# Pacing the Pool engine's embedding-row gathers with small filler instructions

A Trainium2 kernel in raw Bass, reviewed for correctness before it was run.

## The reference

~~~python
import numpy as np
import jax
import jax.numpy as jnp
def _softmax(x, axis=-1):
    return jax.nn.softmax(x, axis=axis)
def _gelu(x):
    return jax.nn.gelu(x, approximate=True)
def _silu(x):
    return jax.nn.silu(x)
def _sigmoid(x):
    return jax.nn.sigmoid(x)
def _layernorm(x, axis=-1, eps=1e-05):
    m = jnp.mean(x, axis=axis, keepdims=True)
    v = jnp.var(x, axis=axis, keepdims=True)
    return (x - m) / jnp.sqrt(v + eps)
def _scatter_add(tgt, idx, src, axis=0):
    return tgt.at[idx].add(src)
def _segment_sum(src, seg, n):
    return jax.ops.segment_sum(src, seg, n)
kernel_name = 'mk_dlrm_tower_d1_rec_r8_d3a3b1'
def setup_inputs(seed: int=0):
    np.random.seed(seed)
    _w = jnp.asarray
    def _rec_inputs():
        import jax
        import jax.numpy as jnp
        _tk = jax.random.key(seed)
        ids = jnp.stack([jax.random.randint(jax.random.fold_in(_tk, 200 + f), (512,), 0, v, jnp.int32) for f, v in enumerate([12500, 12500, 125000, 12500, 1000, 12500, 1000, 1250, 1250, 12500, 1250, 1000, 12500, 1000, 1250, 1250, 12500, 1000, 12500, 1250, 1000, 1250, 1250, 1250, 1250, 1000])], axis=1)
        tbl_0 = 0.05 * jax.random.normal(jax.random.fold_in(_tk, 500 + 0), (12500, 128), jnp.float32)
        tbl_1 = 0.05 * jax.random.normal(jax.random.fold_in(_tk, 500 + 1), (12500, 128), jnp.float32)
        tbl_2 = 0.05 * jax.random.normal(jax.random.fold_in(_tk, 500 + 2), (125000, 128), jnp.float32)
        tbl_3 = 0.05 * jax.random.normal(jax.random.fold_in(_tk, 500 + 3), (12500, 128), jnp.float32)
        tbl_4 = 0.05 * jax.random.normal(jax.random.fold_in(_tk, 500 + 4), (1000, 128), jnp.float32)
        tbl_5 = 0.05 * jax.random.normal(jax.random.fold_in(_tk, 500 + 5), (12500, 128), jnp.float32)
        tbl_6 = 0.05 * jax.random.normal(jax.random.fold_in(_tk, 500 + 6), (1000, 128), jnp.float32)
        tbl_7 = 0.05 * jax.random.normal(jax.random.fold_in(_tk, 500 + 7), (1250, 128), jnp.float32)
        tbl_8 = 0.05 * jax.random.normal(jax.random.fold_in(_tk, 500 + 8), (1250, 128), jnp.float32)
        tbl_9 = 0.05 * jax.random.normal(jax.random.fold_in(_tk, 500 + 9), (12500, 128), jnp.float32)
        tbl_10 = 0.05 * jax.random.normal(jax.random.fold_in(_tk, 500 + 10), (1250, 128), jnp.float32)
        tbl_11 = 0.05 * jax.random.normal(jax.random.fold_in(_tk, 500 + 11), (1000, 128), jnp.float32)
        tbl_12 = 0.05 * jax.random.normal(jax.random.fold_in(_tk, 500 + 12), (12500, 128), jnp.float32)
        tbl_13 = 0.05 * jax.random.normal(jax.random.fold_in(_tk, 500 + 13), (1000, 128), jnp.float32)
        tbl_14 = 0.05 * jax.random.normal(jax.random.fold_in(_tk, 500 + 14), (1250, 128), jnp.float32)
        tbl_15 = 0.05 * jax.random.normal(jax.random.fold_in(_tk, 500 + 15), (1250, 128), jnp.float32)
        tbl_16 = 0.05 * jax.random.normal(jax.random.fold_in(_tk, 500 + 16), (12500, 128), jnp.float32)
        tbl_17 = 0.05 * jax.random.normal(jax.random.fold_in(_tk, 500 + 17), (1000, 128), jnp.float32)
        tbl_18 = 0.05 * jax.random.normal(jax.random.fold_in(_tk, 500 + 18), (12500, 128), jnp.float32)
        tbl_19 = 0.05 * jax.random.normal(jax.random.fold_in(_tk, 500 + 19), (1250, 128), jnp.float32)
        tbl_20 = 0.05 * jax.random.normal(jax.random.fold_in(_tk, 500 + 20), (1000, 128), jnp.float32)
        tbl_21 = 0.05 * jax.random.normal(jax.random.fold_in(_tk, 500 + 21), (1250, 128), jnp.float32)
        tbl_22 = 0.05 * jax.random.normal(jax.random.fold_in(_tk, 500 + 22), (1250, 128), jnp.float32)
        tbl_23 = 0.05 * jax.random.normal(jax.random.fold_in(_tk, 500 + 23), (1250, 128), jnp.float32)
        tbl_24 = 0.05 * jax.random.normal(jax.random.fold_in(_tk, 500 + 24), (1250, 128), jnp.float32)
        tbl_25 = 0.05 * jax.random.normal(jax.random.fold_in(_tk, 500 + 25), (1000, 128), jnp.float32)
        _rk = jax.random.fold_in(_tk, 7)
        r_dense_features = -0.000292821 + 1.00034 * jax.random.normal(jax.random.fold_in(_rk, 101), (512, 128), jnp.float32)
        W_top1 = 0.0405887 * jax.random.normal(jax.random.fold_in(_tk, 801), (607, 512), jnp.float32)
        W_top2 = 0.0441942 * jax.random.normal(jax.random.fold_in(_tk, 802), (512, 256), jnp.float32)
        W_top3 = 0.0625 * jax.random.normal(jax.random.fold_in(_tk, 803), (256, 1), jnp.float32)
        b_top1 = jnp.zeros((512,), jnp.float32)
        b_top2 = jnp.zeros((256,), jnp.float32)
        return (r_dense_features, ids, tbl_0, tbl_1, tbl_2, tbl_3, tbl_4, tbl_5, tbl_6, tbl_7, tbl_8, tbl_9, tbl_10, tbl_11, tbl_12, tbl_13, tbl_14, tbl_15, tbl_16, tbl_17, tbl_18, tbl_19, tbl_20, tbl_21, tbl_22, tbl_23, tbl_24, tbl_25, W_top1, b_top1, W_top2, b_top2, W_top3)
    r_dense_features, ids, tbl_0, tbl_1, tbl_2, tbl_3, tbl_4, tbl_5, tbl_6, tbl_7, tbl_8, tbl_9, tbl_10, tbl_11, tbl_12, tbl_13, tbl_14, tbl_15, tbl_16, tbl_17, tbl_18, tbl_19, tbl_20, tbl_21, tbl_22, tbl_23, tbl_24, tbl_25, W_top1, b_top1, W_top2, b_top2, W_top3 = _rec_inputs()
    def _L0_rec_setup():
        import jax, jax.numpy as jnp
        import numpy as np
        F = 26
        _TRIU_I, _TRIU_J = np.triu_indices(F + 1, k=1)
        key = jax.random.key(seed)
        k1, k2 = jax.random.split(key)
        B, D = (4096, 128)
        dense_features = jax.random.normal(k1, (B, D), dtype=jnp.float32)
        sparse_features = jax.random.normal(k2, (B, F, D), dtype=jnp.float32)
        return {'dense_features': dense_features, 'sparse_features': sparse_features}
    _L0_rec_all = _L0_rec_setup()
    _L0_rec_in = {k: v for k, v in _L0_rec_all.items() if k in ()}
    del _L0_rec_all
    return {'r_dense_features': r_dense_features, 'ids': ids, 'tbl_0': tbl_0, 'tbl_1': tbl_1, 'tbl_2': tbl_2, 'tbl_3': tbl_3, 'tbl_4': tbl_4, 'tbl_5': tbl_5, 'tbl_6': tbl_6, 'tbl_7': tbl_7, 'tbl_8': tbl_8, 'tbl_9': tbl_9, 'tbl_10': tbl_10, 'tbl_11': tbl_11, 'tbl_12': tbl_12, 'tbl_13': tbl_13, 'tbl_14': tbl_14, 'tbl_15': tbl_15, 'tbl_16': tbl_16, 'tbl_17': tbl_17, 'tbl_18': tbl_18, 'tbl_19': tbl_19, 'tbl_20': tbl_20, 'tbl_21': tbl_21, 'tbl_22': tbl_22, 'tbl_23': tbl_23, 'tbl_24': tbl_24, 'tbl_25': tbl_25, 'W_top1': W_top1, 'b_top1': b_top1, 'W_top2': W_top2, 'b_top2': b_top2, 'W_top3': W_top3}
def reference(r_dense_features, ids, tbl_0, tbl_1, tbl_2, tbl_3, tbl_4, tbl_5, tbl_6, tbl_7, tbl_8, tbl_9, tbl_10, tbl_11, tbl_12, tbl_13, tbl_14, tbl_15, tbl_16, tbl_17, tbl_18, tbl_19, tbl_20, tbl_21, tbl_22, tbl_23, tbl_24, tbl_25, W_top1, b_top1, W_top2, b_top2, W_top3):
    import jax
    import jax.numpy as jnp
    def _L0_rec_ref(dense_features, sparse_features):
        import jax, jax.numpy as jnp
        import numpy as np
        F = 26
        _TRIU_I, _TRIU_J = np.triu_indices(F + 1, k=1)
        combined = jnp.concatenate([dense_features[:, None, :], sparse_features], axis=1)
        interactions = jnp.einsum('bfd,bgd->bfg', combined, combined)
        interactions_flat = interactions[:, _TRIU_I, _TRIU_J]
        return jnp.concatenate([dense_features, interactions_flat], axis=1)
    e = jnp.stack([tbl_0[ids[:, 0]], tbl_1[ids[:, 1]], tbl_2[ids[:, 2]], tbl_3[ids[:, 3]], tbl_4[ids[:, 4]], tbl_5[ids[:, 5]], tbl_6[ids[:, 6]], tbl_7[ids[:, 7]], tbl_8[ids[:, 8]], tbl_9[ids[:, 9]], tbl_10[ids[:, 10]], tbl_11[ids[:, 11]], tbl_12[ids[:, 12]], tbl_13[ids[:, 13]], tbl_14[ids[:, 14]], tbl_15[ids[:, 15]], tbl_16[ids[:, 16]], tbl_17[ids[:, 17]], tbl_18[ids[:, 18]], tbl_19[ids[:, 19]], tbl_20[ids[:, 20]], tbl_21[ids[:, 21]], tbl_22[ids[:, 22]], tbl_23[ids[:, 23]], tbl_24[ids[:, 24]], tbl_25[ids[:, 25]]], axis=1)
    z = _L0_rec_ref(r_dense_features, e)
    z = z.reshape(z.shape[0], -1)
    h = jnp.concatenate([z, r_dense_features], axis=1)
    h = jnp.maximum(h @ W_top1 + b_top1, 0.0)
    h = jnp.maximum(h @ W_top2 + b_top2, 0.0)
    y = h @ W_top3
    return y
_drawn_inputs = setup_inputs
def setup_inputs(seed=0):
    import zlib
    import numpy as np
    out = dict(_drawn_inputs(seed))
    spreads = {'b_top1': (0.0, 0.1), 'b_top2': (0.0, 0.1)}
    factors = {}
    for name, (base, spread) in spreads.items():
        noise = np.random.default_rng([zlib.crc32(name.encode()), seed]).standard_normal(out[name].shape)
        drawn = base * np.exp(spread * noise) if base else spread * noise
        out[name] = jnp.asarray(drawn.astype(out[name].dtype))
    for name, factor in factors.items():
        out[name] = (out[name] * factor).astype(out[name].dtype)
    return out
~~~

## The kernel before

This version passed the check below.

~~~python
import concourse.bass as bass
from concourse import mybir
from contextlib import ExitStack
N_TABLES = 26
NF = N_TABLES + 1
B, D = 512, 128
P = 128
TILES = B // P
H1, H2 = 512, 256
ROWS = [12500, 12500, 125000, 12500, 1000, 12500, 1000, 1250, 1250, 12500, 1250, 1000, 12500, 1000, 1250, 1250,
        12500, 1000, 12500, 1250, 1000, 1250, 1250, 1250, 1250, 1000]
SMALL = [4, 7, 6, 11, 13, 17, 20, 25, 8, 10]
GATHERED = [t for t in range(N_TABLES) if t not in SMALL]
TP_ROWS = 125
SPREAD = TP_ROWS // 16 * 16
MAX_CHUNKS = max(ROWS[t] for t in SMALL) // TP_ROWS
ORDER = [0] + [t + 1 for t in GATHERED] + [t + 1 for t in SMALL]
POS_GATHERED, POS_SMALL = 1, 1 + len(GATHERED)
GROUPS = [(t, f, min(f + 4, len(GATHERED))) for t in range(TILES) for f in range(0, len(GATHERED), 4)]
GROUPS_BEFORE = [sum(g[0] < t for g in GROUPS) for t in range(TILES + 1)]
DIAGS = (NF - 1) // 2
PAIRS = DIAGS * NF
CHUNKS = 3
CHUNK = PAIRS // CHUNKS
SQ = 32
SPAN = NF + DIAGS
HALF = B // (2 * TILES)
UNITS = B // HALF
BATCHES = [(t * P, P) for t in range(TILES)]
def pair_rows():
    rows = []
    for d in range(1, DIAGS + 1):
        for f in range(NF):
            i, j = sorted((ORDER[f], ORDER[(f + d) % NF]))
            rows.append(D + i * NF - i * (i + 1) // 2 + (j - i - 1))
    return rows
def dlrm_tower(nc, ids, ids_small, dense, tables, w_dense, w_pairs, b1, w2, b2, w3, ident_src, rownum_src, out):
    fp32, fp32r, i16, i32, u32 = (mybir.dt.float32, mybir.dt.float32r, mybir.dt.int16, mybir.dt.int32,
                                  mybir.dt.uint32)
    ALU, ACT = mybir.AluOpType, mybir.ActivationFunctionType
    K = len(SMALL)
    NG = len(GATHERED)
    RAWS, SPLITS, HOTS, ACT_HOTS = 5, 4, 5, 2
    LOOKS = [(0, 1), (1, 2)] + [(k, k + 2) for k in range(2, K, 2)]
    FIRST_PARTS = [(0, 2), (2, 4), (4, 8)]
    ROW_TILES = 2
    HALVED = (1, 2, 3)
    WARM_UPS = 13
    WEIGHT_LOADS = 6
    ID_LOADS = [(0, 1), (1, 2), (2, 4), (4, 6), (6, K)]
    with ExitStack() as ctx:
        def sb(name, shape, dt=fp32):
            return ctx.enter_context(nc.sbuf_tensor(name, shape, dt))
        def ps(name, shape):
            return ctx.enter_context(nc.psum_tensor(name, shape, fp32))
        def sem(name):
            return ctx.enter_context(nc.semaphore(name))
        idx = sb("idx", [P, TILES, N_TABLES], i32)
        ident = sb("ident", [P, P])
        rownum = sb("rownum", [P, 2 * MAX_CHUNKS])
        ids_rep = sb("ids_rep", [P, K, B], i16)
        raw = sb("raw", [P, RAWS, MAX_CHUNKS * D])
        hi = sb("hi", [TP_ROWS, SPLITS, MAX_CHUNKS * D], fp32r)
        lo = sb("lo", [TP_ROWS, SPLITS, MAX_CHUNKS * D], fp32r)
        hot = sb("hot", [TP_ROWS, HOTS, 2 * B], fp32r)
        act_hot = sb("act_hot", [TP_ROWS, ACT_HOTS, 2 * B], fp32r)
        distance = sb("distance", [TP_ROWS, 2 * B])
        rows = sb("rows", [P, ROW_TILES, NG, D])
        dense_sb = sb("dense_sb", [P, TILES, D])
        dense_t = sb("dense_t", [D, B])
        feat = sb("feat", [D, B, SQ])
        pairs = sb("pairs", [P, 2, CHUNKS, P])
        wds = sb("wds", [P, H1])
        b2_sb = sb("b2_sb", [P, H2 // P])
        w3_sb = sb("w3_sb", [P, H2 // P])
        y = sb("y", [1, B])
        warm = sb("warm", [P, 4 * P], mybir.dt.bfloat16)
        SLOT = (K - RAWS) % RAWS
        spent = raw[:, SLOT:SLOT + 2, :].rearrange("p s n -> p (s n)")
        wp = spent[0:CHUNK + 1, 0:CHUNKS * H1].rearrange("p (c n) -> p c n", c=CHUNKS)
        wd = spent[:, CHUNKS * H1:(CHUNKS + 2) * H1].rearrange("p (a n) -> p a n", a=2)
        w2_sb = raw[:, (SLOT + 2) % RAWS, 0:H1 // P * H2].rearrange("p (k n) -> p k n", k=H1 // P)
        h2 = raw[:, (SLOT + 2) % RAWS, H1 // P * H2:H1 // P * H2 + H2]
        gram_t = raw[:, (SLOT + 3) % RAWS, :]
        pairs_s = raw[:, (SLOT + 4) % RAWS, 0:2 * PAIRS].rearrange("p (a n) -> p a n", a=2)
        h1 = raw[:, (SLOT + 4) % RAWS, 2 * PAIRS:2 * PAIRS + H1]
        turn_ps = ps("turn_ps", [P, 2, 4 * P])
        gram_a = ps("gram_a", [P, SQ * SQ])
        gram_b = ps("gram_b", [P, SQ * SQ])
        mlp_ps = ps("mlp_ps", [P, 2, 4 * P])
        gram_ps = [gram_a, gram_b]
        idx_in = sem("idx_in")
        const_in = sem("const_in")
        dense_in = sem("dense_in")
        weights_in = sem("weights_in")
        rownum_in = sem("rownum_in")
        ids_in = [sem(f"ids_in{i}") for i in range(len(ID_LOADS))]
        low_in = sem("low_in")
        first_in = sem("first_in")
        part_in = [sem(f"part_in{i}") for i in range(len(FIRST_PARTS) + 2 * len(HALVED))]
        table_in = [sem(f"table_in{k}") for k in range(K)]
        rows_in = [sem(f"rows_in{n}") for n in range(len(GROUPS))]
        hi_done = sem("hi_done")
        lo_done = sem("lo_done")
        hot_done = sem("hot_done")
        hot_used = sem("hot_used")
        distance_done = sem("distance_done")
        act_hot_done = sem("act_hot_done")
        act_hot_used = sem("act_hot_used")
        look_out = sem("look_out")
        turn_done = sem("turn_done")
        turn_out = sem("turn_out")
        dense_out = sem("dense_out")
        warm_cleared = sem("warm_cleared")
        ones_done = sem("ones_done")
        wsum_done = sem("wsum_done")
        gram_done = sem("gram_done")
        gram_half = sem("gram_half")
        gram_out = sem("gram_out")
        picked = sem("picked")
        picked_act = sem("picked_act")
        last_turn = sem("last_turn")
        chunk_act, chunk_dve = sem("chunk_act"), sem("chunk_dve")
        gaps_done = sem("gaps_done")
        h1_act, h1_dve = sem("h1_act"), sem("h1_dve")
        h2_act, h2_dve = sem("h2_act"), sem("h2_dve")
        h1_done, h1_out = sem("h1_done"), sem("h1_out")
        h2_done, h2_out = sem("h2_done"), sem("h2_out")
        y_done, y_out = sem("y_done"), sem("y_out")
        stored = sem("stored")
        def chunks(k):
            return ROWS[SMALL[k]] // TP_ROWS
        def parts(k):
            if k == 0:
                return [(c0 * D, c1 * D) for c0, c1 in FIRST_PARTS]
            w = chunks(k) * D
            return [(0, w // 2), (w // 2, w)] if k in HALVED else [(0, w)]
        def loads_of(k):
            return [i for i, (k0, k1) in enumerate(ID_LOADS) if k0 <= k < k1][0]
        LAST_PAIR = (K - 1) // 2
        def look_banks(pair):
            return gram_ps[(LAST_PAIR - pair + 1) % 2]
        LOOK_COPIES = LAST_PAIR + 2
        PARTS = [(k, i) for k in range(2) for i in range(len(parts(k)))]
        PARTS += [(2, 0), (3, 0), (2, 1), (3, 1)] + [(k, 0) for k in range(4, K)]
        SPLIT = {part: n + 1 for n, part in enumerate(PARTS)}
        def last_split(k):
            return max(SPLIT[k, i] for i in range(len(parts(k))))
        def ids_of(k0, k1):
            return ids_rep[0:TP_ROWS, k0:k1, :].rearrange("p k b -> p (k b)")
        def row_column(k, c):
            return MAX_CHUNKS + c if chunks(k) == MAX_CHUNKS else c
        def skewed_gram(first, end):
            whole = gram_t[:, :]
            return bass.AP(whole.tensor, whole.offset + SQ + (SQ + 1) * first,
                           [whole.ap[0], [SQ, DIAGS], [SQ + 1, end - first]])
        def picked_pairs(u, first, end):
            return pairs_s[:, u % 2, :].rearrange("p (d f) -> p d f", f=NF)[:, :, first:end]
        def own_columns(turned):
            return bass.AP(turned.tensor, turned.offset, [*turned.ap[:-1], [2 * SQ, 2], [2, SQ // 2], [SQ + 1, 2]])
        def units_of(q):
            b0, n = BATCHES[q]
            return range(b0 // HALF, (b0 + n) // HALF)
        def batch_of(u):
            return [q for q in range(len(BATCHES)) if u in units_of(q)][0]
        N_LOOKS = len(LOOKS)
        ACT_CHUNKS = [2 if chunks(k0) == MAX_CHUNKS else 1 for k0, k1 in LOOKS]
        DVE_CHUNKS = [chunks(k0) - ACT_CHUNKS[u] for u, (k0, k1) in enumerate(LOOKS)]
        HOTS_BEFORE = [sum(DVE_CHUNKS[:u]) for u in range(N_LOOKS + 1)]
        ACT_HOTS_BEFORE = [sum(ACT_CHUNKS[:u]) for u in range(N_LOOKS + 1)]
        def look_of(k):
            return [u for u, (k0, k1) in enumerate(LOOKS) if k0 <= k < k1][0]
        EARLY = [[], [0], [1], [2], [3, 4], [5, 6]]
        DENSE_AFTER = 3
        GRAM_PIECES = 1
        H1_PIECES = H1 // P
        last_u = UNITS - 1
        last_q = len(BATCHES) - 1
        group = sum(len(e) for e in EARLY)
        def rows_until(end):
            nonlocal group
            steps = [("rows", n) for n in range(group, end)]
            group = max(group, end)
            return steps
        def gram_pieces(u, first, end):
            return [("gram", (u, i)) for i in range(first, end)]
        def hidden1_pieces(q, first, end):
            return [("hidden1", (q, m)) for m in range(first, end)]
        STEPS = [("dense", 0), ("dense", 1)] + gram_pieces(0, 0, 1) + gram_pieces(1, 0, 1) + rows_until(8)
        STEPS += gram_pieces(2, 0, 1) + [("pairs", 0), ("pairs", 1)] + gram_pieces(3, 0, 1) + rows_until(9)
        STEPS += hidden1_pieces(0, 0, 2) + [("pairs", 2)] + rows_until(10) + hidden1_pieces(0, 2, 3)
        STEPS += [("pairs", 3)] + rows_until(11) + hidden1_pieces(0, 3, 4) + hidden1_pieces(1, 0, 2)
        STEPS += [("hidden2", 0)] + hidden1_pieces(1, 2, 3) + rows_until(12) + hidden1_pieces(1, 3, 4)
        STEPS += [("output", 0)] + gram_pieces(4, 0, 1) + gram_pieces(5, 0, 1)
        STEPS += [("hidden2", 1), ("dense", 2), ("output", 1), ("pairs", 4), ("pairs", 5)] + rows_until(14)
        STEPS += hidden1_pieces(2, 0, 4) + rows_until(15) + [("hidden2", 2)] + rows_until(16)
        STEPS += gram_pieces(6, 0, 1) + gram_pieces(7, 0, 1)
        STEPS += [("pairs", 6), ("output", 2), ("pick", 7), ("last_dense", 3), ("pairs", 7), ("finish", 3)]
        JOBS = []
        for u in range(N_LOOKS):
            JOBS += [("turn_dense", 0)] * (u == DENSE_AFTER) + [("rows", n) for n in EARLY[u]]
        JOBS += [step for step in STEPS if step[0] in ("rows", "pairs")]
        JOB = {job: i for i, job in enumerate(JOBS)}
        wide_ps = [mlp_ps[:, last_q % 2, 0:P], gram_a[:, 0:P], gram_a[:, 4 * P:5 * P],
                   turn_ps[:, (JOB["pairs", last_u] + 1) % 2, 0:P]]
        def own_row(q, c):
            return pairs[0:CHUNK, q % 2, c, P - HALF:P].rearrange("p (j s e) -> p j s e", j=2, e=2)
        last_places = [turn_ps[0:CHUNK, JOB["pairs", last_u] % 2, 0:P], gram_b[0:CHUNK, 0:P], gram_b[0:CHUNK, 4 * P:5 * P]]
        block = ctx.enter_context(nc.Block())
        @block.sync
        def _(sp):
            def load_ids(i):
                k0, k1 = ID_LOADS[i]
                row = ids_small[k0:k1, :].rearrange("(a k) b -> a (k b)", a=1)
                sp.dma_start(ids_rep[:, k0:k1, :].rearrange("p k b -> p (k b)"),
                             row.to_broadcast([P, (k1 - k0) * B])).then_inc(ids_in[i], 16)
            def source(k):
                return tables[SMALL[k]].rearrange("(p c) d -> p (c d)", c=chunks(k))
            def load_low(k):
                end = chunks(k) * D
                sp.dma_start(raw[SPREAD:TP_ROWS, k, 0:end], source(k)[SPREAD:TP_ROWS]).then_inc(first_in if k == 0 else low_in, 16)
            def load_part(k, i):
                w0, w1 = parts(k)[i]
                landed = first_in if (k, i) == (0, 0) else part_in[SPLIT[k, i] - 1]
                sp.dma_start(raw[0:SPREAD, k, w0:w1], source(k)[0:SPREAD, w0:w1]).then_inc(landed, 16)
                if k >= 2:
                    sp.dma_start(raw[SPREAD:TP_ROWS, k, w0:w1],
                                 source(k)[SPREAD:TP_ROWS, w0:w1]).then_inc(landed, 16)
            def load_table(k):
                end = chunks(k) * D
                sp.dma_start(raw[0:SPREAD, k % RAWS, 0:end], source(k)[0:SPREAD]).then_inc(table_in[k], 16)
                sp.dma_start(raw[SPREAD:TP_ROWS, k % RAWS, 0:end], source(k)[SPREAD:TP_ROWS]).then_inc(table_in[k], 16)
            sp.dma_start(idx[:], ids).then_inc(idx_in, 16)
            load_part(0, 0)
            load_low(0)
            load_part(0, 1)
            load_part(0, 2)
            load_ids(1)
            load_part(1, 0)
            load_low(1)
            load_part(1, 1)
            load_part(2, 0)
            load_ids(2)
            load_part(3, 0)
            sp.dma_start(ident[:], ident_src).then_inc(const_in, 16)
            load_part(2, 1)
            load_part(3, 1)
            load_table(4)
            load_ids(3)
            for k in range(RAWS, K):
                sp.wait_ge(lo_done, last_split(k - RAWS))
                load_table(k)
                if k == RAWS:
                    load_ids(4)
                    sp.dma_start(dense_sb[:], dense.rearrange("(t p) d -> p t d", p=P)).then_inc(dense_in, 16)
            sp.wait_ge(lo_done, last_split(K - RAWS + 1))
            sp.dma_start(wp[0:CHUNK, :, :], w_pairs.rearrange("(c p) n -> p c n", p=CHUNK)).then_inc(weights_in, 16)
            sp.dma_start(wp[CHUNK:CHUNK + 1, 0, :], b1.rearrange("(a n) -> a n", a=1)).then_inc(weights_in, 16)
            sp.dma_start(wd[:], w_dense.rearrange("(a p) n -> p a n", p=P)).then_inc(weights_in, 16)
            sp.wait_ge(lo_done, last_split(K - RAWS + 2))
            sp.dma_start(w2_sb[:], w2.rearrange("(k p) n -> p k n", p=P)).then_inc(weights_in, 16)
            sp.dma_start(b2_sb[:], b2.rearrange("(p k) -> p k", k=H2 // P)).then_inc(weights_in, 16)
            sp.dma_start(w3_sb[:], w3.rearrange("(p k) o -> p (k o)", k=H2 // P)).then_inc(weights_in, 16)
            sp.wait_ge(y_out, len(BATCHES))
            sp.dma_start(out.rearrange("b o -> o b"), y[:]).then_inc(stored, 16)
            sp.wait_ge(stored, 16)
        @block.gpsimd
        def _(pool):
            nc.gpsimd.memset(pairs[:], 1.0).then_inc(ones_done, 1)
            pool.wait_ge(idx_in, 16)
            for n, (t, f0, f1) in enumerate(GROUPS):
                if t >= ROW_TILES:
                    pool.wait_ge(turn_done, JOB["rows", n - GROUPS_BEFORE[ROW_TILES]] + 1)
                for f in range(f0, f1):
                    tab = GATHERED[f]
                    nc.gpsimd.indirect_dma_start(
                        rows[:, t % ROW_TILES, f, :], None, tables[tab][:, :],
                        bass.IndirectOffsetOnAxis(ap=idx[:, t, tab:tab + 1].bitcast(u32), axis=0),
                    ).then_inc(rows_in[n], 16)
        @block.tensor
        def _(pe):
            def transpose_dense():
                job = JOB["turn_dense", 0]
                pe.wait_ge(const_in, 16)
                pe.wait_ge(dense_in, 16)
                if job >= 2:
                    pe.wait_ge(turn_out, job - 1)
                for t in range(TILES):
                    last = nc.tensor.transpose(turn_ps[:, job % 2, t * P:(t + 1) * P], dense_sb[:, t, :], ident[:])
                last.then_inc(turn_done, 1)
            def transpose_group(n):
                job = JOB["rows", n]
                t, f0, f1 = GROUPS[n]
                if n == 0:
                    pe.wait_ge(const_in, 16)
                pe.wait_ge(rows_in[n], 16 * (f1 - f0))
                if job >= 2:
                    pe.wait_ge(turn_out, job - 1)
                for f in range(f0, f1):
                    last = nc.tensor.transpose(turn_ps[:, job % 2, (f - f0) * P:(f - f0 + 1) * P],
                                               rows[:, t % ROW_TILES, f, :], ident[:])
                last.then_inc(turn_done, 1)
            def one_hot(u, c):
                if c < DVE_CHUNKS[u]:
                    n = HOTS_BEFORE[u] + c
                    pe.wait_ge(hot_done, n + 1)
                    return hot[:, n % HOTS, :], hot_used
                n = ACT_HOTS_BEFORE[u] + c - DVE_CHUNKS[u]
                pe.wait_ge(act_hot_done, n + 1)
                return act_hot[:, n % ACT_HOTS, :], act_hot_used
            def product(k, c, part, columns):
                first, last = part is hi and c == 0, part is lo and c == chunks(k) - 1
                return nc.tensor.matmul(look_banks(k // 2)[:, k % 2 * B:(k % 2 + 1) * B],
                                        part[:, k % SPLITS, c * D:(c + 1) * D], columns, start=first, stop=last)
            def first_look_up():
                for i, (w0, w1) in enumerate(parts(0)):
                    pe.wait_ge(hi_done, i + 1)
                    for c in range(w0 // D, w1 // D):
                        columns, used = one_hot(0, c)
                        product(0, c, hi, columns[:, 0:B])
                    pe.wait_ge(lo_done, i + 1)
                    for c in range(w0 // D, w1 // D):
                        columns, used = one_hot(0, c)
                        product(0, c, lo, columns[:, 0:B]).then_inc(used, 1)
            def look_up(u):
                k0, k1 = LOOKS[u]
                if k0 >= 4:
                    pe.wait_ge(look_out, k0 // 2 - 1)
                if k0 == 1:
                    for i, (w0, w1) in enumerate(parts(1)):
                        pe.wait_ge(lo_done, SPLIT[1, i])
                        for c in range(w0 // D, w1 // D):
                            columns, used = one_hot(u, c)
                            product(1, c, hi, columns[:, 0:B])
                            product(1, c, lo, columns[:, 0:B]).then_inc(used, 1)
                    return
                starts = [w0 // D for w0, w1 in parts(k0)]
                for c in range(chunks(k0)):
                    if c in starts:
                        pe.wait_ge(lo_done, SPLIT[k1 - 1, starts.index(c)])
                    columns, used = one_hot(u, c)
                    for k in range(k0, k1):
                        product(k, c, hi, columns[:, (k - k0) * B:(k - k0 + 1) * B])
                        done = product(k, c, lo, columns[:, (k - k0) * B:(k - k0 + 1) * B])
                    done.then_inc(used, 1)
            def gram(u, piece):
                if piece == 0:
                    if u % 2 == 0:
                        pe.wait_ge(turn_out, JOB["rows", GROUPS_BEFORE[u // 2 + 1] - 1] + 1)
                    if u == 0:
                        pe.wait_ge(gaps_done, 1)
                        pe.wait_ge(look_out, LOOK_COPIES - 1)
                    if u == 1:
                        pe.wait_ge(look_out, LOOK_COPIES)
                    if u >= 2:
                        pe.wait_ge(gram_out, u - 1)
                found = gram_ps[u % 2][:, :].rearrange("p (s e g) -> p s e g", e=2, g=SQ)
                half = SQ // 2
                for s in range(piece * half // GRAM_PIECES, (piece + 1) * half // GRAM_PIECES):
                    for j in range(2):
                        b = u * HALF + j * SQ + 2 * s
                        two = feat[:, b:b + 2, :].rearrange("p e f -> p (e f)")[:, 0:SQ + NF]
                        last = nc.tensor.matmul(found[2 * j * SQ:2 * j * SQ + SQ + NF, s, :, 0:NF], two, feat[:, b:b + 2, 0:NF],
                                                start=True, stop=True)
                if piece == GRAM_PIECES - 1:
                    last.then_inc(gram_done, 1)
            def turn_pairs(u):
                job = JOB["pairs", u]
                pe.wait_ge(picked, u + 1)
                if u == last_u:
                    pe.wait_ge(picked_act, 1)
                pe.wait_ge(turn_out, job - 1)
                for c in range(CHUNKS):
                    place = last_places[c] if u == last_u else turn_ps[0:CHUNK, job % 2, c * P:(c + 1) * P]
                    last = nc.tensor.transpose(place, pairs_s[:, u % 2, c * CHUNK:(c + 1) * CHUNK], ident[:])
                    if u == last_u:
                        last.then_inc(last_turn, 1)
                if u < last_u:
                    last.then_inc(turn_done, 1)
            def dense(q):
                b0, n = BATCHES[q]
                if q == 0:
                    pe.wait_ge(weights_in, 16 * WEIGHT_LOADS)
                    pe.wait_ge(wsum_done, 1)
                    pe.wait_ge(dense_out, 1)
                if q >= 2:
                    pe.wait_ge(y_out, q - 1)
                for m in range(H1_PIECES):
                    nc.tensor.matmul(mlp_ps[:, q % 2, m * P:m * P + n], wds[:, m * P:(m + 1) * P],
                                     dense_t[:, b0:b0 + n], start=(m == 0), stop=False,
                                     skip_group_check=True)
            def hidden1(q, m):
                n = BATCHES[q][1]
                if m == 0:
                    pe.wait_ge(turn_out, JOB["pairs", units_of(q)[-1]] + 1)
                o = mlp_ps[:, q % 2, m * P:m * P + n]
                cols = slice(m * P, (m + 1) * P)
                for c in range(CHUNKS):
                    k = CHUNK + 1 if c == 0 else CHUNK
                    last = nc.tensor.matmul(o, wp[0:k, c, cols], pairs[0:k, q % 2, c, 0:n], start=False,
                                            stop=(c == CHUNKS - 1), skip_group_check=True)
                if m == H1_PIECES - 1:
                    last.then_inc(h1_done, 1)
            def hidden2(q):
                n = BATCHES[q][1]
                pe.wait_ge(h1_out, q + 1)
                for m in range(H2 // P):
                    for k in range(H1 // P):
                        w = w2_sb[:, k, :].rearrange("p (q m) -> p m q", m=H2 // P)[:, m, :]
                        last = nc.tensor.matmul(mlp_ps[:, q % 2, m * P:m * P + n], w, h1[:, k * P:k * P + n],
                                                start=(k == 0), stop=(k == H1 // P - 1))
                last.then_inc(h2_done, 1)
            def finish(q):
                for c in range(CHUNKS):
                    if c % 2 == 0:
                        pe.wait_ge(chunk_act, c // 2 + 1)
                    else:
                        pe.wait_ge(chunk_dve, 1)
                    for m in range(H1_PIECES):
                        k = CHUNK + 1 if c == 0 else CHUNK
                        last = nc.tensor.matmul(wide_ps[m], wp[0:k, c, m * P:(m + 1) * P], pairs[0:k, q % 2, c, :],
                                                start=False, stop=(c == CHUNKS - 1))
                        if c == CHUNKS - 1:
                            last.then_inc(h1_done, 1)
                for k in range(H1_PIECES):
                    if k % 2 == 0:
                        pe.wait_ge(h1_dve, k // 2 + 1)
                    else:
                        pe.wait_ge(h1_act, k // 2 + 1)
                    for m in range(H2 // P):
                        w = w2_sb[:, k, :].rearrange("p (q m) -> p m q", m=H2 // P)[:, m, :]
                        last = nc.tensor.matmul(gram_b[:, m * 4 * P:m * 4 * P + P], w, h1[:, k * P:(k + 1) * P],
                                                start=(k == 0), stop=(k == H1_PIECES - 1))
                        if k == H1_PIECES - 1:
                            last.then_inc(h2_done, 1)
                pe.wait_ge(y_out, q)
                for k in range(H2 // P):
                    if k == 0:
                        pe.wait_ge(h2_act, 1)
                    else:
                        pe.wait_ge(h2_dve, 1)
                    last = nc.tensor.matmul(mlp_ps[0:1, (q + 1) % 2, 0:P], w3_sb[:, k:k + 1], h2[:, k * P:(k + 1) * P],
                                            start=(k == 0), stop=(k == H2 // P - 1))
                last.then_inc(y_done, 1)
            def finish_dense(q, first, end):
                b0, n = BATCHES[q]
                if first == 0:
                    pe.wait_ge(y_out, q - 1)
                    pe.wait_ge(gram_out, last_u)
                else:
                    pe.wait_ge(turn_out, JOB["pairs", last_u])
                for m in range(first, end):
                    nc.tensor.matmul(wide_ps[m], wds[:, m * P:(m + 1) * P], dense_t[:, b0:b0 + n],
                                     start=True, stop=False)
            def output(q):
                n = BATCHES[q][1]
                pe.wait_ge(h2_out, q + 1)
                for k in range(H2 // P):
                    last = nc.tensor.matmul(mlp_ps[0:1, q % 2, 0:n], w3_sb[:, k:k + 1], h2[:, k * P:k * P + n],
                                            start=(k == 0), stop=(k == H2 // P - 1))
                last.then_inc(y_done, 1)
            pe.wait_ge(warm_cleared, 1)
            for i in range(WARM_UPS):
                nc.tensor.matmul(turn_ps[:, 0, :], warm[:, 0:P], warm[:], start=True, stop=True)
            first_look_up()
            for u in range(1, N_LOOKS):
                look_up(u)
                if u == DENSE_AFTER:
                    transpose_dense()
                for n in EARLY[u]:
                    transpose_group(n)
            for step, n in STEPS:
                if step == "rows":
                    transpose_group(n)
                elif step == "gram":
                    gram(*n)
                elif step == "hidden1":
                    hidden1(*n)
                elif step == "dense":
                    dense(n)
                elif step == "last_dense":
                    finish_dense(n, 0, H1_PIECES - 1)
                elif step == "pairs":
                    if n == last_u:
                        finish_dense(last_q, H1_PIECES - 1, H1_PIECES)
                    turn_pairs(n)
                elif step == "hidden2":
                    hidden2(n)
                elif step == "output":
                    output(n)
                elif step == "finish":
                    finish(n)
        @block.scalar
        def _(act):
            def copy_dense():
                job = JOB["turn_dense", 0]
                act.wait_ge(turn_done, job + 1)
                nc.scalar.copy(dense_t[:], turn_ps[:, job % 2, :]).then_inc(dense_out, 1)
                nc.scalar.copy(feat[:, :, 0], turn_ps[:, job % 2, :]).then_inc(turn_out, 1)
            def copy_group(n):
                job = JOB["rows", n]
                t, f0, f1 = GROUPS[n]
                act.wait_ge(turn_done, job + 1)
                nc.scalar.copy(feat[:, t * P:(t + 1) * P, POS_GATHERED + f0:POS_GATHERED + f1],
                               turn_ps[:, job % 2, 0:(f1 - f0) * P].rearrange("p (f b) -> p b f", f=f1 - f0),
                               ).then_inc(turn_out, 1)
            def split_high(k, first, end):
                if k >= SPLITS:
                    act.wait_ge(act_hot_used, ACT_HOTS_BEFORE[look_of(k - SPLITS) + 1])
                for i in range(first, end):
                    w0, w1 = parts(k)[i]
                    if (k, i) == (0, 0):
                        act.wait_ge(first_in, 32)
                    elif k in HALVED or k == 0:
                        if (k, i) == (1, 0):
                            act.wait_ge(low_in, 16)
                        act.wait_ge(part_in[SPLIT[k, i] - 1], 32 if k >= 2 else 16)
                    else:
                        act.wait_ge(table_in[k], 32)
                    nc.scalar.copy(hi[:, k % SPLITS, w0:w1], raw[0:TP_ROWS, k % RAWS, w0:w1]).then_inc(hi_done, 1)
            def act_one_hots(u, first, end):
                k0, k1 = LOOKS[u]
                wide = (k1 - k0) * B
                if u == 0:
                    act.wait_ge(rownum_in, 16)
                act.wait_ge(ids_in[loads_of(k1 - 1)], 16)
                for i in range(first, end):
                    n = ACT_HOTS_BEFORE[u] + i
                    col = row_column(k0, DVE_CHUNKS[u] + i)
                    if n >= 1:
                        act.wait_ge(act_hot_done, n)
                    nc.scalar.activation(distance[:, 0:wide], ids_of(k0, k1), ACT.Abs, scale=-1.0,
                                         bias=rownum[0:TP_ROWS, col:col + 1]).then_inc(distance_done, 1)
                    act.wait_ge(distance_done, n + 1)
                    if n >= ACT_HOTS:
                        act.wait_ge(act_hot_used, n - ACT_HOTS + 1)
                    nc.scalar.activation(act_hot[:, n % ACT_HOTS, 0:wide], distance[:, 0:wide], ACT.Relu, scale=-1.0,
                                         bias=1.0).then_inc(act_hot_done, 1)
            def copy_lookups(pair):
                k0, k1 = 2 * pair, min(2 * pair + 2, K)
                act.wait_ge(act_hot_used, ACT_HOTS_BEFORE[look_of(k1 - 1) + 1])
                found = look_banks(pair)[:, 0:(k1 - k0) * B].rearrange("p (k b) -> p b k", k=k1 - k0)
                for b0, b1 in [(0, HALF), (HALF, B)] if pair == LAST_PAIR else [(0, B)]:
                    nc.scalar.copy(feat[:, b0:b1, POS_SMALL + k0:POS_SMALL + k1], found[:, b0:b1, :]).then_inc(look_out, 1)
            def copy_pairs(u):
                job, q = JOB["pairs", u], batch_of(u)
                col = u * HALF - BATCHES[q][0]
                if u == 0:
                    act.wait_ge(ones_done, 1)
                if q >= 2 and u == units_of(q)[0]:
                    act.wait_ge(h1_done, q - 1)
                if u == last_u:
                    for c in (0, 2):
                        act.wait_ge(last_turn, c + 1)
                        nc.scalar.copy(own_row(q, c), own_columns(last_places[c])).then_inc(chunk_act, 1)
                    return
                act.wait_ge(turn_done, job + 1)
                turned = turn_ps[0:CHUNK, job % 2, 0:CHUNKS * P].rearrange("p (c b) -> p c b", c=CHUNKS)
                kept = pairs[0:CHUNK, q % 2, :, col:col + HALF].rearrange("p c (j s e) -> p c j s e", j=2, e=2)
                nc.scalar.copy(kept, own_columns(turned)).then_inc(turn_out, 1)
            def relu2(q):
                n = BATCHES[q][1]
                act.wait_ge(h2_done, q + 1)
                if q >= 1:
                    act.wait_ge(y_done, q)
                for m in range(H2 // P):
                    last = nc.scalar.activation(h2[:, m * P:m * P + n], mlp_ps[:, q % 2, m * P:m * P + n],
                                                ACT.Relu, bias=b2_sb[:, m:m + 1])
                last.then_inc(h2_out, 1)
            def pick_first(u):
                act.wait_ge(gram_half, u + 1)
                act.wait_ge(turn_done, JOB["pairs", u - 2] + 1)
                nc.scalar.copy(picked_pairs(u, 0, NF - DIAGS), skewed_gram(0, NF - DIAGS)).then_inc(picked_act, 1)
            def finish(q):
                b0, n = BATCHES[q]
                act.wait_ge(h2_done, q)
                for m in (1, 3):
                    act.wait_ge(h1_done, q + m + 1)
                    nc.scalar.activation(h1[:, m * P:m * P + n], wide_ps[m], ACT.Relu).then_inc(h1_act, 1)
                act.wait_ge(y_done, q)
                act.wait_ge(h2_done, q + 1)
                nc.scalar.activation(h2[:, 0:n], gram_b[:, 0:n], ACT.Relu, bias=b2_sb[:, 0:1]).then_inc(h2_act, 1)
                act.wait_ge(y_done, q + 1)
                nc.scalar.copy(y[0:1, b0:b0 + n], mlp_ps[0:1, (q + 1) % 2, 0:n]).then_inc(y_out, 1)
            def copy_output(q):
                b0, n = BATCHES[q]
                act.wait_ge(y_done, q + 1)
                nc.scalar.copy(y[0:1, b0:b0 + n], mlp_ps[0:1, q % 2, 0:n]).then_inc(y_out, 1)
            act.dma_start(rownum[:], rownum_src).then_inc(rownum_in, 16)
            act.dma_start(ids_rep[:, 0, :], ids_small[0:1, :].to_broadcast([P, B])).then_inc(ids_in[0], 16)
            split_high(0, 0, 2)
            act_one_hots(0, 0, ACT_CHUNKS[0])
            split_high(0, 2, 3)
            split_high(1, 0, 2)
            act_one_hots(1, 0, ACT_CHUNKS[1])
            split_high(2, 0, 1)
            split_high(3, 0, 1)
            for n in EARLY[1]:
                copy_group(n)
            act_one_hots(2, 0, ACT_CHUNKS[2])
            split_high(2, 1, 2)
            split_high(3, 1, 2)
            copy_lookups(0)
            for u in range(2, N_LOOKS):
                if u + 1 < N_LOOKS:
                    k0, k1 = LOOKS[u + 1]
                    split_high(k0, 0, 1)
                if u - 1 == DENSE_AFTER:
                    copy_dense()
                for n in EARLY[u - 1] if u > 2 else ():
                    copy_group(n)
                if u > 2:
                    copy_lookups(u - 2)
                if u + 1 < N_LOOKS:
                    split_high(k0 + 1, 0, 1)
                    act_one_hots(u + 1, 0, ACT_CHUNKS[u + 1])
            copy_lookups(LAST_PAIR)
            for n in EARLY[N_LOOKS - 1]:
                copy_group(n)
            act.wait_ge(weights_in, 16 * WEIGHT_LOADS)
            for step, n in STEPS:
                if step == "rows":
                    copy_group(n)
                elif step == "pick":
                    pick_first(n)
                elif step == "pairs":
                    copy_pairs(n)
                elif step == "hidden2":
                    relu2(n)
                elif step == "output":
                    copy_output(n)
                elif step == "finish":
                    finish(n)
        @block.vector
        def _(dve):
            def split_low(k, first, end):
                for i in range(first, end):
                    w0, w1 = parts(k)[i]
                    dve.wait_ge(hi_done, SPLIT[k, i])
                    nc.vector.tensor_tensor(lo[:, k % SPLITS, w0:w1], raw[0:TP_ROWS, k % RAWS, w0:w1],
                                            hi[:, k % SPLITS, w0:w1].bitcast(fp32),
                                            ALU.subtract).then_inc(lo_done, 1)
            def one_hots(u, c0, c1):
                k0, k1 = LOOKS[u]
                if u == 0:
                    dve.wait_ge(rownum_in, 16)
                dve.wait_ge(ids_in[loads_of(k1 - 1)], 16)
                for c in range(c0, c1):
                    n = HOTS_BEFORE[u] + c
                    if n >= HOTS:
                        dve.wait_ge(hot_used, n - HOTS + 1)
                    col = row_column(k0, c)
                    nc.vector.tensor_scalar(hot[:, n % HOTS, 0:(k1 - k0) * B], ids_of(k0, k1),
                                            rownum[0:TP_ROWS, col:col + 1], None, ALU.is_equal).then_inc(hot_done, 1)
            def turn_gram(u):
                dve.wait_ge(gram_done, u + 1)
                if u >= 1:
                    dve.wait_ge(picked, u)
                src = gram_ps[u % 2][:, :].rearrange("p (s g) -> p g s", g=SQ)
                dst = gram_t[:, :].rearrange("p (g f) -> p g f", f=SQ)
                nc.vector.transpose(dst[:, 0:NF, :], src[:, 0:NF, :]).then_inc(gram_half, 1)
                nc.vector.transpose(dst[:, NF:SPAN, :], src[:, 0:DIAGS, :]).then_inc(gram_out, 1)
                dve.wait_ge(gram_out, u + 1)
                if u >= 2:
                    dve.wait_ge(turn_done, JOB["pairs", u - 2] + 1)
                first = NF - DIAGS if u == last_u else 0
                nc.vector.tensor_copy(picked_pairs(u, first, NF), skewed_gram(first, NF)).then_inc(picked, 1)
            def relu1(q):
                n = BATCHES[q][1]
                dve.wait_ge(h1_done, q + 1)
                if q >= 1:
                    dve.wait_ge(h2_done, q)
                nc.vector.tensor_scalar(h1[:].rearrange("p (m b) -> p m b", b=P)[:, :, 0:n],
                                        mlp_ps[:, q % 2, :].rearrange("p (m b) -> p m b", b=P)[:, :, 0:n],
                                        0.0, None, ALU.max).then_inc(h1_out, 1)
            def finish(q):
                n = BATCHES[q][1]
                dve.wait_ge(last_turn, 2)
                dve.wait_ge(h1_done, q - 1)
                nc.vector.tensor_copy(own_row(q, 1), own_columns(last_places[1])).then_inc(chunk_dve, 1)
                dve.wait_ge(h2_done, q)
                for m in (0, 2):
                    dve.wait_ge(h1_done, q + m + 1)
                    nc.vector.tensor_scalar(h1[:, m * P:m * P + n], wide_ps[m], 0.0, None,
                                            ALU.max).then_inc(h1_dve, 1)
                dve.wait_ge(y_done, q)
                dve.wait_ge(h2_done, q + 2)
                nc.vector.tensor_scalar(h2[:, P:P + n], gram_b[:, 4 * P:4 * P + n], b2_sb[:, 1:2], 0.0,
                                        ALU.add, ALU.max).then_inc(h2_dve, 1)
            nc.vector.memset(warm[:].bitcast(u32), 0).then_inc(warm_cleared, 1)
            nc.vector.memset(feat[:, :, NF:SQ], 0.0).then_inc(gaps_done, 1)
            for i, (c0, c1) in enumerate(FIRST_PARTS):
                one_hots(0, c0, min(c1, DVE_CHUNKS[0]))
                split_low(0, i, i + 1)
            split_low(1, 0, 1)
            one_hots(1, 0, 5)
            split_low(1, 1, 2)
            one_hots(1, 5, DVE_CHUNKS[1])
            split_low(2, 0, 1)
            split_low(3, 0, 1)
            one_hots(2, 0, 3)
            split_low(2, 1, 2)
            split_low(3, 1, 2)
            one_hots(2, 3, DVE_CHUNKS[2])
            for u in range(3, N_LOOKS):
                for k in range(*LOOKS[u]):
                    split_low(k, 0, 1)
                one_hots(u, 0, DVE_CHUNKS[u])
            dve.wait_ge(weights_in, 16 * WEIGHT_LOADS)
            nc.vector.tensor_tensor(wds[:], wd[:, 0, :], wd[:, 1, :], ALU.add).then_inc(wsum_done, 1)
            for step, n in STEPS:
                if step == "gram" and n[1] == GRAM_PIECES - 1:
                    turn_gram(n[0])
                elif step == "hidden1" and n[1] == H1_PIECES - 1:
                    relu1(n[0])
                elif step == "finish":
                    finish(n)
def kernel(**inputs):
    import numpy as np
    import concourse.bacc as bacc
    from concourse.bass_utils import run_bass_kernel_spmd
    nc = bacc.Bacc("TRN2", target_bir_lowering=False, num_devices=1)
    arrays = {}
    def give(name, a):
        name = "in_" + name
        a = np.ascontiguousarray(a)
        arrays[name] = a
        return nc.dram_tensor(name, a.shape, mybir.dt.from_np(a.dtype), kind="ExternalInput").ap()
    w1 = np.asarray(inputs["W_top1"])
    ids = np.asarray(inputs["ids"])
    n_pairs = CHUNKS * CHUNK
    rownum = np.concatenate([np.arange(P)[:, None] * c + np.arange(MAX_CHUNKS)[None, :] for c in (8, 10)], 1)
    args = [
        give("ids", ids.reshape(TILES, P, N_TABLES).transpose(1, 0, 2)),
        give("ids_small", np.ascontiguousarray(ids.T[SMALL]).view(np.int16)[:, ::2]),
        give("dense", inputs["r_dense_features"]),
        [give(f"tbl_{t}", inputs[f"tbl_{t}"]) for t in range(N_TABLES)],
        give("w_dense", np.concatenate([w1[0:D], w1[D + n_pairs:]], 0)),
        give("w_pairs", w1[pair_rows()]),
        give("b1", inputs["b_top1"]),
        give("w2", inputs["W_top2"]),
        give("b2", inputs["b_top2"]),
        give("w3", inputs["W_top3"]),
        give("ident", np.eye(P, dtype=np.float32)),
        give("rownum", rownum.astype(np.float32)),
    ]
    out = nc.dram_tensor("out_0", (B, 1), mybir.dt.float32, kind="ExternalOutput").ap()
    dlrm_tower(nc, *args, out)
    return run_bass_kernel_spmd(nc, [arrays], core_ids=[0]).results[0]["out_0"]
~~~

## The change

The Pool queue issues 64 indirect gathers in 16 groups, and the later groups are not needed until well after the first lookups have run. From group 3 on, the change places a tiny Pool instruction after every gather, so that the gathers are issued at a gentler pace and disturb the early table loads and Vector work less. The filler writes a dedicated one-column scratch tensor that nothing reads, so the computed result should stay the same.

~~~diff
--- before.py
+++ after.py
@@ -45,8 +45,9 @@
     FIRST_PARTS = [(0, 2), (2, 4), (4, 8)]
     ROW_TILES = 2
     HALVED = (1, 2, 3)
     WARM_UPS = 13
+    PAUSED_FROM = 3
     WEIGHT_LOADS = 6
     ID_LOADS = [(0, 1), (1, 2), (2, 4), (4, 6), (6, K)]
     with ExitStack() as ctx:
         def sb(name, shape, dt=fp32):
@@ -74,8 +75,9 @@
         b2_sb = sb("b2_sb", [P, H2 // P])
         w3_sb = sb("w3_sb", [P, H2 // P])
         y = sb("y", [1, B])
         warm = sb("warm", [P, 4 * P], mybir.dt.bfloat16)
+        pause = sb("pause", [P, 1])
         SLOT = (K - RAWS) % RAWS
         spent = raw[:, SLOT:SLOT + 2, :].rearrange("p s n -> p (s n)")
         wp = spent[0:CHUNK + 1, 0:CHUNKS * H1].rearrange("p (c n) -> p c n", c=CHUNKS)
         wd = spent[:, CHUNKS * H1:(CHUNKS + 2) * H1].rearrange("p (a n) -> p a n", a=2)
@@ -276,8 +278,10 @@
                     nc.gpsimd.indirect_dma_start(
                         rows[:, t % ROW_TILES, f, :], None, tables[tab][:, :],
                         bass.IndirectOffsetOnAxis(ap=idx[:, t, tab:tab + 1].bitcast(u32), axis=0),
                     ).then_inc(rows_in[n], 16)
+                    if n >= PAUSED_FROM:
+                        nc.gpsimd.memset(pause[:], 0.0)
         @block.tensor
         def _(pe):
             def transpose_dense():
                 job = JOB["turn_dense", 0]
~~~

## The check

The check is the build for the chip, then a run in the instruction-level simulator with its race detector on. The run must end, and the outputs must be finite and agree with the reference within bounds. The ways it can end:

A. it passes
B. a data race: two accesses to the same memory (SBUF, PSUM or DRAM) that nothing orders, a PSUM bank conflict among them
C. a semaphore race: a wait that different increments can meet, or an increment or clear that is not ordered with a wait and can change what the wait sees
D. deadlock or hang: instructions wait on each other for ever, whether the build finds the cycle, the simulator stops, or the run times out
E. NaN or inf turns up in an output or on the way
F. wrong values: finite, but they differ from the reference by more than the check allows
G. a read of memory that was never written or still holds another tile's data, or an access out of bounds
H. the build refuses the kernel: no space, an operand or instruction that the hardware rules do not allow, or a check of the builder such as low-precision accumulation
I. the chip stops the program with an error

## The review, before the run

**What changed.** There is one new SBUF tensor, `pause = sb("pause", [P, 1])`. The loop in `block.gpsimd` gains one instruction, `nc.gpsimd.memset(pause[:], 0.0)`, under `if n >= PAUSED_FROM`. Semaphores, waits and every other engine's stream are untouched.

**Counts.** `GATHERED` has 16 tables, so there are 4 groups of 4 gathers per tile and 16 groups in all. The memset sits inside `for f in range(f0, f1)`, so groups 3 to 15 emit 13 × 4 = 52 memsets. All 52 write the same 4 bytes on all 128 partitions.

**Ordering of `pause` (least trusted).**
- The memset carries no `.then_inc`, and no Pool wait refers to it. Between the memset at n=3, f=12 and the one at n=3, f=13 there is only an indirect DMA start.
- Groups 3 to 7 have no wait at all. From n=8 there is `pool.wait_ge(turn_done, ...)`, once per group. It tracks PE transposes fed by DMA completions, and no memset increments anything on that path.
- So 51 consecutive write-after-write pairs rest on Pool program order alone. The Trainium skill's "GPSIMD Engine Reference" says consecutive Pool instructions are not a barrier and that completion gates only what waits on the semaphore. On silicon each Q7 core rewrites its own partitions with the same zero, so the value is harmless. A race detector looks at ordering, not at values.

**How the passing code treats same-engine reuse.**
- ACT waits `act.wait_ge(act_hot_done, n)` before rewriting `distance`, although the earlier reader and writer are both on ACT.
- DVE waits `dve.wait_ge(picked, u)` before rewriting `gram_t`, although its own copy was the reader. For the last unit, ACT also reads `gram_t`, but nothing rewrites it afterwards.
- `hot`, `lo`, `hi`, `h1`, `h2` and `pairs_s` are rewritten only after a semaphore chain through PE.
- The only unsynchronised rewrites are on PE: the 13 warm-up matmuls into `turn_ps[:, 0, :]` and the accumulations. PE writes land in issue order, so they do not license the same on Pool.
- Nothing in the earlier version shows a non-PE engine overwriting its own bytes without a wait.
- Against this, `relu2` increments only after its second activation, so in-order completion within an engine is accepted. If the detector extends that to whole program order, the memsets pass.

**Deadlock.** Pool still waits for `JOB["rows", n - 8] + 1`. For n=8 the value is 1 and for n=15 it is 9. Those PE jobs need only row groups 0 to 7, which Pool issues without such a wait. A memset waits on nothing, so there is no cycle.

**Semaphores.** `rows_in[n]` still gets 4 × 16 and PE waits `16 * (f1 - f0)` = 64. No semaphore gains a producer, so there is no new semaphore race.

**Gather buffers.** `rows[:, t % ROW_TILES, f, :]` is reused only after the matching `turn_done` value, as before. Later issue only widens that margin.

**Space.** The listed SBUF tensors sum to about 204,800 bytes per partition against about 208 KiB (212,992) usable. Four more bytes, even padded, fit. `pause` comes last among the SBUF tensors, so no address before it moves.

**Operand legality.** This is an fp32 SBUF memset on Pool, with 128 partitions and no PSUM. The kernel already memsets `pairs` on Pool.

**Uninitialised reads and numerics.** `pause` is never read and feeds no output. Gathers, splits, matmuls and copies are unchanged, so there is no new NaN or wrong value.

**Port sharing.** Pool and DVE share SBUF ports, so extra Pool instructions can shift timing. All cross-engine data still goes through counted waits.

The result turns on whether unsignalled Pool writes to one address count as unordered. The same-engine waits elsewhere suggest they do.

Chances: A 0.40, B 0.54, C 0.01, D 0.02, E 0.003, F 0.007, G 0.005, H 0.01, I 0.005.

Forecast: B.

## The result

The version failed with a data race.

~~~text
RaceCondition: Single-core race (core 0)
WRITE(pause) without proper synchronization with prior op WRITE(pause) which is Pool instruction #19, but this WRITE is only synchronized with Pool instructions through #4.
Prior Instruction I-145 :  PL Memset out=[dt.float32@pause_set:[[1, 128], [1, 1]]] mode=Const constant=0 
Current Instruction I-149 :  PL Memset out=[dt.float32@pause_set:[[1, 128], [1, 1]]] mode=Const constant=0 
~~~

## The repair

A later version passed the same check. Against the failing version:

~~~diff
--- before.py
+++ after.py
@@ -76,7 +76,7 @@
         w3_sb = sb("w3_sb", [P, H2 // P])
         y = sb("y", [1, B])
         warm = sb("warm", [P, 4 * P], mybir.dt.bfloat16)
-        pause = sb("pause", [P, 1])
+        pause = sb("pause", [P, NG * TILES])
         SLOT = (K - RAWS) % RAWS
         spent = raw[:, SLOT:SLOT + 2, :].rearrange("p s n -> p (s n)")
         wp = spent[0:CHUNK + 1, 0:CHUNKS * H1].rearrange("p (c n) -> p c n", c=CHUNKS)
@@ -280,7 +280,7 @@
                         bass.IndirectOffsetOnAxis(ap=idx[:, t, tab:tab + 1].bitcast(u32), axis=0),
                     ).then_inc(rows_in[n], 16)
                     if n >= PAUSED_FROM:
-                        nc.gpsimd.memset(pause[:], 0.0)
+                        nc.gpsimd.memset(pause[:, 4 * n + f - f0:4 * n + f - f0 + 1], 0.0)
         @block.tensor
         def _(pe):
             def transpose_dense():
~~~

## Which parts matter

Each of these was run through the same check:

- only the part of the repair at lines 79 to 79 (from `pause = sb("pause", [P, 1])`) of the failing version: failed with a data race, as before
- only the part of the repair at lines 283 to 283 (from `nc.gpsimd.memset(pause[:], 0.0)`) of the failing version: was refused by the build ("IndexError: slice (Some(12), Some(13), None) for dimension 1 is out of range [0, 1] for [128, 1] /   line 752, in kernel: dlrm_tower(nc, *args, out) /   line 269, in dlrm_tower: @block.gpsimd")

## Why

The fault is the added instruction `nc.gpsimd.memset(pause[:], 0.0)` together with its one-column target `pause = sb("pause", [P, 1])`.

The memset sits inside `for f in range(f0, f1)` and runs for every `n >= PAUSED_FROM`. With `PAUSED_FROM = 3`, 16 groups and 4 gathers per group, it is emitted 13 × 4 = 52 times. Every instance writes the same column on all 128 partitions. That gives 51 pairs of neighbouring writes to the same bytes, besides the pairs that are further apart.

Nothing orders these writes for the checker. The memset has no `.then_inc`, and no Pool wait refers to it. After `pool.wait_ge(idx_in, 16)`, groups 3 to 7 contain no wait at all. From group 8 on, `pool.wait_ge(turn_done, ...)` waits on PE transposes, which depend on gathers landing through `rows_in`. No memset increments anything on that path, so the wait carries no proof that a memset finished.

The tool says this directly. The later `WRITE(pause)` comes after "Pool instruction #19", "but this WRITE is only synchronized with Pool instructions through #4". Both named instructions are the same memset with `dt.float32@pause_set:[[1, 128], [1, 1]]`, so the two writes cover identical bytes. Being on one engine and in program order did not count as ordering, and the two values being equal did not matter either.

The repair changes two lines, and both are needed:

- `pause = sb("pause", [P, NG * TILES])` makes 16 × 4 = 64 columns.
- `pause[:, 4 * n + f - f0:4 * n + f - f0 + 1]` gives each memset its own column. With n from 3 to 15 and f − f0 from 0 to 3, the index runs from 12 to 63 and never repeats. The highest index is 63, inside 64 columns.

The partial runs confirm this. With only the wider tensor, each memset writes all 64 columns through `pause[:]`, so the overlap remains and the run "failed with a data race, as before". With only the column index, the first memset asks for column 12 of a one-column tensor. The build refuses it with "slice (Some(12), Some(13), None) for dimension 1 is out of range [0, 1] for [128, 1]".

The repair adds no ordering. It removes the shared bytes, so there is no longer a conflict to order. That is a real removal of the overlap and not a way of hiding it, although the overlap carried no data anyone used. Columns 0 to 11 are never written and never read.

The gathers, `rows_in`, `turn_done`, and the PE, ACT and DVE streams have nothing to do with the fault. The repair does not touch them.

Three things are not settled. The text does not show which pair of loop trips holds instructions #19 and I-149, or which Pool instruction is #4. It does not show whether the pacing improves the time. A `.then_inc` on each memset with a Pool wait before the next would also order the writes, but that is not run.

## On a chip

No wrong result is to be expected on a chip, so in effect only the checker objects: every write stores the same zero, and nothing in the code reads `pause`. The Trainium skill's "GPSIMD Engine Reference" says that consecutive Pool instructions are not a barrier between the eight cores, but also that each core serves its own 16 partitions, so two of these memsets meet only within one core. This rests on the code and that page; no chip run is shown.

## The review in hindsight

The review named both the cause and the letter. The step that decided it was: "The memset carries no `.then_inc`, and no Pool wait refers to it." It had already counted 52 instances, and it followed that sentence with the 51 neighbouring pairs and with "A race detector looks at ordering, not at values", which is what the message shows.

The second useful step was reading the passing version for precedent. ACT waits `act.wait_ge(act_hot_done, n)` before rewriting `distance`, and DVE waits `dve.wait_ge(picked, u)` before rewriting `gram_t`, although the earlier accesses named there are on the same engine. Those waits suggested that program order alone was not accepted.

It also saw that the `turn_done` waits from group 8 on give no credit to the memsets, so it did not mistake them for ordering.

The real weakness is the split of 0.54 against 0.40. The counterweight was `relu2`, whose single increment after its second activation covers the first. That shows an increment standing for earlier work of its engine. The new memset has no increment on any path back to Pool, so the example gives little support for passing, and the review could have leaned further towards B.

## What to carry to other kernels

When a filler, delay or dummy instruction is added inside a raw loop on an engine other than PE, treat its scratch target like any other buffer: count how many times the same bytes are written and find the wait or explicit drain that orders each pair. The run above shows that two unsignalled Pool memsets of the same bytes fail this check as a race even though they share an engine, write the same constant and are never read. Here, where nothing reads the scratch, giving each instance its own bytes removed the conflict between the writes without a wait; enlarging the tensor while every write still covered all of it did not.
